# A change to a kernel

A Trainium2 kernel in raw Bass. Each change is traced through the code before it is run; then its result is given, and at the end why.

## The inputs

From the reference program:

~~~python
kernel_name = 'mk_xattn_ffn_d2_seqx_r4_9d0046'
~~~

The reference program's inputs, by name, type and shape:

~~~text
x: float32 [2, 512, 1024]
ctx_4096: float32 [2, 1024, 1024]
L0_xattn_wq: float32 [1024, 1024]
L0_xattn_wk: float32 [256, 1024]
L0_xattn_wv: float32 [256, 1024]
L0_xattn_wo: float32 [1024, 1024]
L0_xattn_ln_w: float32 [1024]
L0_ffn_W_base: float32 [1024, 1024]
L0_ffn_b_base: float32 [1024]
L0_ffn_W_router: float32 [8, 1024]
L0_ffn_A: float32 [8, 16, 1024]
L0_ffn_B: float32 [8, 1024, 16]
L1_xattn_Wq: float32 [1024, 4096]
L1_xattn_Wk: float32 [1024, 512]
L1_xattn_Wv: float32 [1024, 512]
L1_xattn_Wo: float32 [4096, 1024]
L1_ffn_A_w: float32 [512, 1024]
L1_ffn_B_w: float32 [1024, 512]
L1_ffn_Wq_w: float32 [16, 1024]
L1_ffn_keys: float32 [64, 16]
~~~

## The kernel

This version passes the check below. Parts that the changes do not touch are left out, as marked.

~~~python
from contextlib import ExitStack
import concourse.bass as bass
from concourse import mybir
F32 = mybir.dt.float32
F32R = mybir.dt.float32r
ALU = mybir.AluOpType
ACT = mybir.ActivationFunctionType
X = mybir.AxisListType.X
ds = bass.ds
P = 128
B, T, D = 2, 512, 1024
S = 1024
DC = D // P
TT = T // P
H0, KV0, HD0 = 32, 8, 32
R0 = H0 // KV0
# ... lines 17 to 19 left out
C0, C1 = S // P, S1 // P
# ... lines 21 to 35 left out
G_KV0, G_Q0, G_WO0, G_K1, G_A0, G_BASE, G_B0, G_V1 = 0, 8, 16, 24, 32, 33, 41, 42
# ... lines 37 to 41 left out
UT = C0 // 2
GT = R0 * UT
NT0 = KV0 * GT
VR, VW = 2 * HD0, 3 * HD0 + 1
NK0 = 3 * HD0
# ... lines 47 to 49 left out
NACC = 96
# ... lines 51 to 58 left out
NST = len(STAGE)
ST_K0, ST_K1, ST_V1, ST_KV1 = 0, 4, 12, 20
PT1 = 3
# ... lines 62 to 68 stand in the diff
    ctx = ExitStack()
    with ctx:
        def sb(name, shape, dt, stack=ctx):
            return stack.enter_context(nc.sbuf_tensor(name, shape, dt))
        def sem(name):
            return ctx.enter_context(nc.semaphore(name))
        k0s = nc.dram_tensor("k0s", [B, 2, KV0 * HD0, S], F32).ap()
        k1s = nc.dram_tensor("k1s", [B, 2, KV1, P, S1], F32).ap()
        sum0s = nc.dram_tensor("sum0s", [B, KV0, R0 * T], F32).ap()
        inv0s = nc.dram_tensor("inv0s", [B, KV0, R0 * T], F32).ap()
# ... lines 79 to 88 left out
        ah = sb("ah", [P, 2, T], F32R)
        al = sb("al", [P, 2, T], F32R)
        sgh, sgl = ah, al
        ident = sb("ident", [P, P], F32)
# ... lines 93 to 104 left out
        rs = sb("rs", [P, 2, TT, R0], F32)
        rinv = sb("rinv", [P, 2, TT, R0], F32)
        pv = sb("pv", [P, TT, 14], F32)
        m8 = sb("m8", [P, TT, 8], F32)
        rp = sb("rp", [P, TT, 8], F32)
# ... lines 110 to 124 stand in the diff
            v0h = sb("v0h", [P, C0, KV0 * HD0], F32R, part)
            v0l = sb("v0l", [P, C0, KV0 * HD0], F32R, part)
            with ExitStack() as inner:
                ch = sb("ch", [P, DC, S], F32R, inner)
                cl = sb("cl", [P, DC, S], F32R, inner)
                craw = sb("craw", [P, 2, S], F32, inner)
                stx = sb("stx", [P, 4, T], F32R, inner)
            with ExitStack() as inner:
                kp = sb("kp", [P, 3, S], F32R, inner)
                qp = sb("qp", [P, 2, R0, T], F32R, inner)
# ... lines 135 to 143 stand in the diff
            pl1 = sb("pl1", [P, PT1, T], F32R, part)
            k1h = sb("k1h", [P, S1], F32R, part)
            k1l = sb("k1l", [P, S1], F32R, part)
            v1h = sb("v1h", [P, C1, P], F32R, part)
            v1l = sb("v1l", [P, C1, P], F32R, part)
            q1h = sb("q1h", [P, 2, T], F32R, part)
            q1l = sb("q1l", [P, 2, T], F32R, part)
            rb1 = sb("rb1", [P, T], F32, part)
        with ExitStack() as part:
            bias_sb = sb("bias_sb", [P, D], F32, part)
            gwide0 = sb("gwide0", [P, TT, P], F32, part)
            logT = sb("logT", [P, T], F32, part)
        with ExitStack() as part:
# ... lines 157 to 163 left out
        ps = ctx.enter_context(nc.psum_tensor("ps", [P, 8, 512], F32))
# ... lines 165 to 168 left out
        SB0 = 0
        OB0 = (6, 7)
        st_bank = lambda u: 2 + 2 * (u % 2)
# ... lines 172 to 203 left out
        q_packed = [[sem(f"q_packed{i}{j}") for j in range(R0)] for i in range(2)]
        k_packed = [sem(f"k_packed{i}") for i in range(2)]
        kv_landed = sem("kv_landed")
        m_packed = [sem(f"m_packed{i}") for i in range(2)]
        vw_ready = sem("vw_ready")
        ones_laid = sem("ones_laid")
        s0_ready = sem("s0_ready")
# ... lines 211 to 221 stand in the diff
        sum0_stored = [sem(f"sum0_stored{i}") for i in range(2)]
        sum0_landed = sem("sum0_landed")
        inv0_done = sem("inv0_done")
# ... lines 225 to 244 left out
        dve_steps = sem("dve_steps")
# ... lines 246 to 254 left out
        def unit1(b, h, j):
            return b * NU + h * R1 + j
        def tile0(b, g, j, u):
# ... lines 258 to 267 stand in the diff
            return b * H1 + h * R1 + j
        ROUTER, ROUTED, LOW0, GATE0, ZB0, GATE1 = 0, 5, 6, 7, 1, (0, 5, 6, 7)
        NLN, NFP, NFA, NFD = 5, 6, 4, 11
# ... lines 271 to 302 left out
        def _(sp):
            def wait(semaphore, value):
                sp.wait_ge(semaphore, value)
                sp.sem_inc(sp_steps, 1)
# ... lines 307 to 313 left out
            with sp.Fori(0, B) as b:
                def load_g(w, src, cols=D, extra=0):
                    wait(g_lo, b * NG + extra + (w + 1))
                    sp.dma_start(graw[:, w % 2, 0:cols], src).then_inc(g_landed[w % 2], 16)
# ... lines 318 to 320 left out
                def rows(w, c, lo=0, n=D):
                    return w[c * P:(c + 1) * P, lo:lo + n]
# ... lines 323 to 330 left out
                for c in range(DC):
                    load_g(G_KV0 + c, rows(w_kv0, c, 0, 512), 512)
                    load_ctx(0, c)
                    if c == 1:
                        wait(out_stored, b * (TT * 16) + 16)
                        sp.dma_start(x[:, :, :], x_in[ds(b, 1)].rearrange("a (t p) d -> p (a t) d", p=P)).then_inc(x_landed, 16)
                def store(i, acc, dst_h, dst_l):
                    wait(acc_evac, b * NACC + (acc + 2))
                    high, low = stage(i)
                    sp.dma_start(dst_h, high.bitcast(F32)).then_inc(st_done[STAGE[i]], 16)
                    sp.dma_start(dst_l, low.bitcast(F32)).then_inc(st_done[STAGE[i]], 16)
                def wait_stores(first, last):
                    for slot in sorted(set(STAGE[first:last])):
                        wait(*stored(b, max(i for i in range(first, last) if STAGE[i] == slot)))
# ... lines 345 to 348 left out
                def v1_dst(part, c):
                    return v1s[ds(b, 1), part, c].rearrange("a p n -> p (a n)")
                load_g(G_Q0, wq0_tile(0))
                load_g(G_Q0 + 1, wq0_tile(1))
                for i in range(4):
                    store(ST_K0 + i, A_KV0 + i, k0_dst(0, i), k0_dst(1, i))
                load_g(G_Q0 + 2, wq0_tile(2))
                load_g(G_Q0 + 3, wq0_tile(3))
                def pack_k(g):
                    for r in range(3):
                        sp.dma_start(kp[r * HD0:(r + 1) * HD0, g % 3, :].bitcast(F32),
                                     k0s[ds(b, 1), r // 2, g * HD0:(g + 1) * HD0, :].rearrange("a p s -> p (a s)")).then_inc(k_packed[g % 2], 16)
                def pack_q(g, j):
                    for r in range(3):
# ... lines 363 to 372 stand in the diff
                def load_sums(g):
                    wait(sum0_stored[0], sum0_count(b, g, 2))
                    wait(sum0_stored[1], sum0_count(b, g, 3))
                    sp.dma_start(sum0[:, :], sum0s[ds(b, 1), g, :].rearrange("a (p n) -> (a p) n", p=P)).then_inc(sum0_landed, 16)
                def store_inverses(g):
                    wait(inv0_done, b * KV0 + g + 1)
                    sp.dma_start(inv0s[ds(b, 1), g, :].rearrange("a (p n) -> (a p) n", p=P), inv0[:, :]).then_inc(inv0_stored, 16)
                def load_inverses(g):
                    wait(inv0_stored, b * (KV0 * 16) + (g + 1) * 16)
                    if g > 0:
                        wait(act0_done, b * KV0 + g)
                    for j in range(R0):
                        sp.dma_start(rb0[j * HD0:(j + 1) * HD0, :],
                                     inv0s[ds(b, 1), g, j * T:(j + 1) * T].to_broadcast([HD0, T])).then_inc(rb0_landed, 16)
                wait_stores(ST_K0, ST_K1)
                wait(acc_evac, b * NACC + (A_KV0 + 9))
                pack_k(0)
                pack_k(1)
                wait(acc_evac, b * NACC + (A_Q0 + 2))
                for j in range(R0):
                    pack_q(0, j)
                load_g(G_Q0 + 4, wq0_tile(4))
                wait(acc_evac, b * NACC + (A_Q0 + 3))
                for j in range(R0):
                    pack_q(1, j)
                for g in range(5, KV0):
                    load_g(G_Q0 + g, wq0_tile(g))
                load_g(G_WO0, rows(wo0, 0))
# ... lines 401 to 436 stand in the diff
                for c in range(4, DC):
                    load_g(G_WO0 + c, rows(wo0, c))
                    load_ctx(1, c - 2)
                load_ctx(1, 6)
                load_g(G_K1, rows(w_kv1, 0, 0, 512), 512)
                load_ctx(1, 7)
                for c in range(1, DC):
                    load_g(G_K1 + c, rows(w_kv1, c, 0, 512), 512)
                load_g(G_A0, a0.rearrange("(c p) n -> p c n", p=P))
                load_g(G_BASE, rows(wbase, 0))
# ... lines 447 to 455 left out
                def load_k1(h, lo, hi):
                    for part, dst in ((0, k1h), (1, k1l)):
                        sp.dma_start(dst[:, lo:hi].bitcast(F32), k1s[ds(b, 1), part, ds(h, 1), :, lo:hi].rearrange("a h p s -> p (a h s)")).then_inc(kv_landed, 16)
                def load_v1(h, lo, hi):
                    for part, dst in ((0, v1h), (1, v1l)):
                        sp.dma_start(dst[:, lo:hi, :].bitcast(F32), v1s[ds(b, 1), part, lo:hi, :, ds(h * HD1, HD1)].rearrange("a c p n -> p (a c) n")).then_inc(kv_landed, 16)
# ... lines 462 to 482 left out
                def head_weights(h, more):
                    for j in range(1, R1):
                        load_q(head1(b, h, j), wq1_tile(h * R1 + j))
                    for c in range(DC):
                        if c == 4 and more:
                            load_q(head1(b, h + 1, 0), wq1_tile((h + 1) * R1))
                            wait(s_ready, tile1(b, h + 1, 0, 0))
                            load_k1(h + 1, 0, S)
                            load_k1(h + 1, S, S1)
                            wait(p_used, chunk1(b, h + 1, 0, 0) + NUSED)
# ... lines 493 to 498 left out
                for c in range(DC):
                    load_g(G_Z + c, rows(aw, c, 0, N1), N1)
                for c in range(ZB):
                    load_g(G_BW + c, rows(bw, c))
                for t in range(TT):
                    wait(acc_evac, b * NACC + (A_BW + 2 * t + 3))
                    sp.dma_start(out[ds(b, 1), t * P:(t + 1) * P].rearrange("a p d -> p (a d)"), x[:, t, :]).then_inc(out_stored, 16)
            sp.wait_ge(out_stored, B * (TT * 16) + 16)
        @block.tensor
        def _(pe):
            def mm3(o, wh, wl, mh, ml, start, stop, check=True):
                pe.matmul(o, wh, mh, start=start, stop=False, skip_group_check=not check)
                pe.matmul(o, wh, ml, start=False, stop=False, skip_group_check=not check)
                return pe.matmul(o, wl, mh, start=False, stop=stop, skip_group_check=not check)
# ... lines 513 to 519 stand in the diff
                    pe.wait_ge(acc_evac, b * NACC + (n + 1))
                def gemm(w0, extra, acc, chunks, before=None):
                    n = len(chunks)
                    for c in range(n):
                        s = (w0 + c) % 2
                        for wait in chunks[c][0]:
                            wait()
                        pe.wait_ge(g_lo, G(b, w0 + c) + extra)
                        first, last = c == 0, c == n - 1
                        for k in range(8):
                            if first and before is not None:
                                before(k)
                            for o, wh, wl, mh, ml, opens, check in chunks[c][1](c, s, k):
                                mm = mm3(o, wh, wl, mh, ml, first and opens, last, check)
                            if k == 7:
                                mm.then_inc(g_used, 1)
                            elif last:
                                mm.then_inc(acc_done, 1)
                def evacuated(n, extra=0):
                    def wait(k):
                        pe.wait_ge(acc_evac, b * NACC + extra + (n + k + 2))
                    return wait
# ... lines 542 to 553 left out
                def transpose_x(p, before=None):
                    for t in range(TT):
                        pe.wait_ge(xn_ready, b * (4 * TT) + (p * TT + t + 1))
                        for c in range(DC):
                            if t == 0 and before is not None:
                                before(c)
                            tr = pe.transpose(ps[:, c, t * P:(t + 1) * P], xn[:, t, c * P:(c + 1) * P], ident[:, :])
                            if t == TT - 1:
                                tr.then_inc(xt_ready, 1)
                def split_x(p):
                    def wait(c):
# ... lines 565 to 590 stand in the diff
                        if g == 0:
                            split_x(0)(c)
                        w = slice(c * P, (c + 1) * P)
# ... lines 594 to 603 stand in the diff
                        pe.wait_ge(qt_lo, head1(b, h, j) + 1)
                        if j >= 3:
                            pe.wait_ge(rb_done, unit1(b, h, j) - 1)
                    for c in cs:
                        mm = mm3(ps[:, q_bank(j), :], qwh[:, c, :], qwl[:, c, :], xh[:, c, :], xl[:, c, :], c == 0, c == DC - 1)
                    if cs[-1] == DC - 1:
                        mm.then_inc(qt_done, 1)
                def transpose_p(bank, e, c, exps):
                    if c == 0:
                        pe.wait_ge(e_done, exps)
                    for t in range(TT):
                        tr = pe.transpose(ps[:, bank, t * P:(t + 1) * P], e[:, t, c * P:(c + 1) * P], ident[:, :])
                    tr.then_inc(t_ready, 1)
                def broadcast_rinv(bank, src, ready, count, u):
                    pe.wait_ge(ready, count)
                    for t in range(TT):
                        tr = pe.transpose(ps[:, bank, t * P:(t + 1) * P], src(t), ident[:, :])
                    tr.then_inc(rb_ready, 1)
# ... lines 622 to 631 stand in the diff
                                       qp[0:NK0 + 2, g % 2, j, :], start=True, stop=True)
                    mm.then_inc(st_ready, 1)
                def pv0(g, j, u):
                    if u == 0:
# ... lines 636 to 666 stand in the diff
                    def bank(c, s, k):
                        w = slice((k // 2) * P, (k // 2 + 1) * P)
# ... lines 669 to 673 left out
                ring_bank = out_bank(lambda c: ah[:, c % 2, :], lambda c: al[:, c % 2, :])
                def output0_read(k):
                    if k in OB0:
                        pe.wait_ge(o0_free, head0(b, KV0 - 1, 2 + OB0.index(k)) + (H0 + 3))
                gemm(G_WO0, 0, A_WO0, [(split_act(X_WO0 + c), ring_bank) for c in range(DC)], output0_read)
# ... lines 679 to 684 left out
                def router(p):
                    for c in range(DC):
                        split_x(p)(c)
                        mm = mm3(ps[:, ROUTER, :], wrh[:, c, :], wrl[:, c, :], xh[:, c, :], xl[:, c, :], c == 0, c == DC - 1)
                    mm.then_inc(ff_pe, 1)
# ... lines 690 to 692 left out
                for c in range(DC):
                    mm = mm3(ps[:, LOW0, :], wa(gh, c), wa(gl, c), xh[:, c, :], xl[:, c, :], c == 0, c == DC - 1)
                    if c == 1:
                        pe.wait_ge(ff_dve, b * NFD + 1)
                        for t in range(TT):
                            tr = pe.transpose(ps[:, ROUTED, t * P:(t + 1) * P], logT[:, t * P:(t + 1) * P], ident[:, :])
                        tr.then_inc(ff_pe, 1)
                mm.then_inc(g_used, 1)
                def banks0_read(k):
# ... lines 702 to 705 left out
                    if k == GATE0:
                        pe.wait_ge(ff_dve, b * NFD + 3)
                        for t in range(TT):
                            tr = pe.transpose(ps[:, GATE0, t * P:(t + 1) * P], gwide0[:, t, :], ident[:, :])
# ... lines 710 to 726 left out
                with pe.Fori(0, KV1) as h:
                    def scores1(j, t):
# ... lines 729 to 733 left out
                        for k in range(3):
                            m = slice(k * 512, (k + 1) * 512)
                            mm = mm3(ps[:, s_bank(j, t) + k, :], q1h[:, j % 2, w], q1l[:, j % 2, w], k1h[:, m], k1l[:, m], True, True)
# ... lines 737 to 784 left out
                for c in range(DC):
                    s = (G_Z + c) % 2
                    pe.wait_ge(g_lo, G(b, G_Z + c))
                    for k in range(ZB):
                        w = slice(k * P, (k + 1) * P)
                        mm = mm3(ps[:, ZB0 + k, :], gh[:, s, w], gl[:, s, w], xh[:, c, :], xl[:, c, :], c == 0, c == DC - 1)
                    mm.then_inc(g_used, 1)
                    if c == 0:
                        pe.wait_ge(ff_dve, b * NFD + 5)
                        for t in range(TT):
                            mm = pe.matmul(ps[:, ROUTED, t * E1:(t + 1) * E1], q16T[:, t * P:(t + 1) * P], keys_sb[:, :], start=True, stop=True)
                        mm.then_inc(ff_pe, 1)
                    if c == 4:
                        pe.wait_ge(ff_dve, b * NFD + 7)
                        for k in range(ZB):
                            for t in range(TT):
                                tr = pe.transpose(ps[:, GATE1[k], t * P:(t + 1) * P], gwide1[:, t, k * P:(k + 1) * P], ident[:, :])
# ... lines 802 to 806 left out
        def _(sc):
            def hi(o, i, scale=1.0):
                return sc.activation(o, i, ACT.Copy, scale=scale)
# ... lines 810 to 816 left out
            with sc.Fori(0, B) as b:
                def g_split(w, extra=0, slots=0):
# ... lines 819 to 821 left out
                    hi(gh[:, w % 2, 0:n], graw[:, w % 2, 0:n]).then_inc(g_hi, 1)
                def q_split(u):
                    sc.wait_ge(q_landed, u * 16 + 16)
                    sc.wait_ge(qt_done, u + 1)
                    hi(qwh[:, :, :], qraw[:, :, :]).then_inc(q_hi, 1)
                def a_split(c, w, extra=0):
                    sc.wait_ge(g_used, G(b, w - 2) + extra)
                    hi(ah[:, c % 2, :], act[:, c, :]).then_inc(a_hi, 1)
                def evac(k, o, phase, w_last):
                    wait_bank(sc, b, phase, k, w_last)
                    hi(o, ps[:, k, :]).then_inc(ev_hi, 1)
                def xt_split(p):
                    for c in range(DC):
                        sc.wait_ge(xt_ready, b * (4 * DC) + (p * DC + c + 1))
                        hi(xh[:, c, :], ps[:, c, :], lnw_sb[:, c:c + 1] if p == 0 else 1.0).then_inc(xt_hi, 1)
                def ctx_split(pas, c):
                    sc.wait_ge(ctx_landed[c % 2], b * (2 * DC * 8) + (pas * DC // 2 + c // 2 + 1) * 16)
                    hi(ch[:, c, :], craw[:, c % 2, :]).then_inc(ctx_hi, 1)
# ... lines 840 to 843 left out
                for k in range(8):
                    evac(k, stage(ST_K0 + k)[0] if k < 4 else v0h[:, 2 * k - 8:2 * k - 6, :].rearrange("p a n -> p (a n)"), F_KV0, G_KV0 + 7)
                g_split(G_Q0 + 1)
# ... lines 847 to 853 stand in the diff
                    sc.wait_ge(g_used, G(b, G_Q0 + g))
                    hi(qh[:, g, :], ps[:, g, :], SCALE0).then_inc(ev_hi, 1)
                    g_split(G_Q0 + g + 2)
                    if g == 5:
                        split_max0(0)
                def q_evac(h, j, o, scale):
                    sc.wait_ge(qt_done, head1(b, h, j) + 2)
                    hi(o, ps[:, q_bank(j), :], scale).then_inc(qt_hi, 1)
                def exp0(g, j, u):
                    n = tile0(b, g, j, u)
# ... lines 864 to 878 stand in the diff
                    sc.wait_ge(t_ready, n + 1)
                    sc.wait_ge(p_used, n + (1 + NUSED - slots))
                    hi(o[:, slot, :], ps[:, bank, :]).then_inc(p_hi, 1)
                def copy_rb(u, o, bank):
                    sc.wait_ge(rb_ready, u + 1)
                    sc.wait_ge(act_done, u + 1)
# ... lines 885 to 897 stand in the diff
                low_out0(KV0 - 1, R0 - 1)
                for c in range(2, DC):
                    g_split(G_WO0 + c)
                    sc.wait_ge(act0_done, b * KV0 + c + 1)
                    a_split(c, G_WO0 + c)
# ... lines 903 to 915 left out
                sc.activation(ex0[:, :, :], comb[:, :, :], ACT.Exp).then_inc(ff_act, 1)
# ... lines 917 to 992 left out
        def _(po):
            po.sem_inc(g_lo, 2)
            po.sem_inc(q_lo, 1)
            po.sem_inc(lo0_pool, NACC)
            po.memset(neghalf[:, :], -0.5).then_inc(pool_c, 1)
            po.memset(ident[:, :], 0.0).then_inc(pool_c, 1)
            po.wait_ge(pool_c, 2)
            po.affine_select(out=ident[:, :], in_=ident[:, :], compare_op=ALU.not_equal, fill=1.0, base=0,
                             pattern=[[-1, P]], channel_multiplier=1).then_inc(const_ready, 1)
            with po.Fori(0, B) as b:
                def lo(o, i, h):
                    return po.tensor_tensor(o, i, h.bitcast(F32), ALU.subtract)
                def g_split(w, extra=0):
                    po.wait_ge(g_hi, b * NG + extra + (w + 1))
                    n = cols_of(w)
                    s = w % 2
                    lo(gl[:, s, 0:n], graw[:, s, 0:n], gh[:, s, 0:n]).then_inc(g_lo, 1)
                def q_split(u):
                    po.wait_ge(q_hi, u + 1)
                    lo(qwl[:, :, :], qraw[:, :, :], qwh[:, :, :]).then_inc(q_lo, 1)
                def inv_root(i):
                    po.wait_ge(ln_dve, b * NLN + (i + 1))
                    po.tensor_tensor(rstd[:, :], ve[:, :], neghalf[:, :], ALU.pow).then_inc(ln_pool, 1)
                def ctx_split(pas, c):
                    po.wait_ge(ctx_hi, b * (2 * DC) + (pas * DC + c + 1))
                    lo(cl[:, c, :], craw[:, c % 2, :], ch[:, c, :]).then_inc(ctx_lo, 1)
                for c in range(DC):
                    g_split(G_KV0 + c)
                    ctx_split(0, c)
                    if c in (3, 5):
# ... lines 1023 to 1033 stand in the diff
                po.sem_inc(pool_steps, 1)
                po.wait_ge(g_lo, G(b, G_Q0 + 3))
                po.sem_inc(pool_steps, 1)
                po.memset(kp[NK0:NK0 + 2, :, :].bitcast(F32), 1.0).then_inc(ones_laid, 1)
                po.wait_ge(ones_laid, b + 1)
# ... lines 1039 to 1051 stand in the diff
                for g in range(KV0):
                    for j in range(R0):
                        for u in range(UT - 1):
                            lo0(g, j, u)
# ... lines 1056 to 1060 left out
                for c in range(2, DC):
                    g_split(G_WO0 + c)
# ... lines 1063 to 1070 left out
                po.wait_ge(xn_ready, b * (4 * TT) + 2 * TT)
                po.wait_ge(bias_landed, b * 16 + 16)
                for t in range(TT):
                    add = po.tensor_tensor(x[:, t, :], x[:, t, :], bias_sb[:, :], ALU.add)
                add.then_inc(bias_added, 1)
# ... lines 1076 to 1089 left out
        @block.vector
        def _(v):
            v.sem_inc(p_lo, NPT)
# ... lines 1093 to 1100 stand in the diff
            for i in range(8 - TOP0):
                v.memset(pv[:, :, E0 + i:E0 + i + 1], -1.0 - i)
                pad = v.memset(rp[:, :, TOP0 + i:TOP0 + i + 1], -1.0 - i)
# ... lines 1104 to 1109 left out
            with v.Fori(0, B) as b:
                links = [0]
                def link(ins):
# ... lines 1113 to 1115 left out
                    v.sem_inc(dve_steps, 1)
                def lo(o, i, h):
                    return v.tensor_tensor(o, i, h.bitcast(F32), ALU.subtract)
# ... lines 1119 to 1154 left out
                def evac(k, i, o, h):
                    v.wait_ge(ev_hi, b * NEV + (i + 1))
                    lo(o, ps[:, k, :], h).then_inc(acc_evac, 1)
                def add_banks(phase, w_last, ph_extra=0, w_extra=0):
                    for k in range(8):
                        wait_bank(v, b, phase, k, w_last, ph_extra, w_extra)
                        xs = x[:, k // 2, (k % 2) * 512:(k % 2 + 1) * 512]
                        v.tensor_tensor(xs, ps[:, k, :], xs, ALU.add).then_inc(acc_evac, 1)
                def added(n):
                    v.wait_ge(acc_evac, b * NACC + (n + 1))
                def a_split(c, i, extra=0):
                    v.wait_ge(a_hi, b * NA + extra + (i + 1))
                    lo(al[:, c % 2, :], act[:, c, :], ah[:, c % 2, :]).then_inc(a_lo, 1)
                v.wait_ge(x_landed, b * 16 + 16)
                norm(0)
                for k in range(8):
                    if k < 4:
                        evac(k, k, *reversed(stage(ST_K0 + k)))
                    else:
# ... lines 1174 to 1195 stand in the diff
                def p_split(n, bank, o, h, slot):
                    v.wait_ge(p_hi, n + 1)
                    lo(o[:, slot, :], ps[:, bank, :], h[:, slot, :]).then_inc(p_lo, 1)
                def invert(u, o, i, exps):
                    v.wait_ge(e_done, exps)
                    v.reciprocal(o, i).then_inc(rinv_done, 1)
                def scale_out(u, o, rb, n):
# ... lines 1203 to 1212 stand in the diff
                                    ALU.add).then_inc(o0_free, 1)
                def invert0(g):
# ... lines 1215 to 1239 stand in the diff
                invert0(KV0 - 1)
                for c in range(2, DC):
                    a_split(c, X_WO0 + c)
                add_banks(F_WO0, G_WO0 + 7)
# ... lines 1244 to 1286 left out
                with v.Fori(0, KV1) as h:
                    def max1(j, t):
                        v.wait_ge(s_ready, tile1(b, h, j, t) + 1)
                        v.tensor_reduce(nmax[:, j % 2, t:t + 1], ps[:, s_bank(j, t):s_bank(j, t) + 3, :].rearrange("p a n -> p (a n)"), X, ALU.max,
                                        negate=True).then_inc(mx_done, 1)
# ... lines 1292 to 1390 left out
~~~

## The check

Each version is built for the chip and then run in the instruction-level simulator with its race detector on. The run must end, and the outputs must be finite and agree with the reference within bounds. A version can fail by a data race, a semaphore race, a deadlock, NaN or inf, wrong values, a read of memory that it has not written, or a refusal by the build. The simulator fills memory that was never written with NaN and refuses most reads of bytes that still belong to an earlier tile.

## Change 1, to the kernel above

~~~diff
--- before.py
+++ after.py
@@ -62,7 +62,9 @@
 NPT = 3
 NUSED = 4
 KVL = 8 * 16
-LAG0, LAG1 = 3, 2
+LAG0, LAG1 = 4, 2
+RP0, RE0 = 4, 2
+NI0 = 2 * GT + 1
 NDV = 34
 def block_program(nc, x_in, ctxT, w_kv0, w_kv1, wq0, wo0, lnw, wbase, bbase, a0, b0, wr0,
                   wq1, wo1, aw, bw, wr1, keysT, out):
@@ -110,15 +112,17 @@
         mr = sb("mr", [P, TT, 14], F32)
         ex0 = sb("ex0", [P, TT, E0], F32)
         comb = sb("comb", [P, TT, E0], F32)
+        half0 = sb("half0", [P, TT, R0, 2], F32)
         nm0 = sb("nm0", [P, TT, R0], F32)
         sum0 = sb("sum0", [P, R0 * T // P], F32)
         inv0 = sb("inv0", [P, R0 * T // P], F32)
         rb0 = sb("rb0", [P, T], F32)
+        nmh, nml = ah[0:R0, 0, :], al[0:R0, 0, :]
         low0 = qraw[:, :, :].rearrange("p (s a) n -> p s (a n)", s=2)
         t4 = sb("t4", [P, 4, TT], F32)
         with ExitStack() as part:
-            ph0 = sb("ph0", [P, UT, 2 * T], F32R, part)
-            pl0 = sb("pl0", [P, UT, 2 * T], F32R, part)
+            ph0 = sb("ph0", [P, RP0, 2 * T], F32R, part)
+            pl0 = sb("pl0", [P, RP0, 2 * T], F32R, part)
         xh = sb("xh", [P, DC, T], F32R)
         xl = sb("xl", [P, DC, T], F32R)
         with ExitStack() as part:
@@ -135,9 +139,9 @@
                 qh = sb("qh", [P, KV0, T], F32R, inner)
                 ql = sb("ql", [P, KV0, T], F32R, inner)
                 vw = sb("vw", [P, 2, C0, VW + 1], F32R, inner)
-                e0 = sb("e0", [P, UT - 1, 2 * T], F32, inner)
-                nmh = sb("nmh", [R0, T], F32R, inner)
-                nml = sb("nml", [R0, T], F32R, inner)
+                vx = sb("vx", [P, 2, 2, VW + 1], F32, inner)
+                e0 = sb("e0", [P, RE0, 2 * T], F32, inner)
+                ex = sb("ex", [P, 2, 2 * T], F32, inner)
         with ExitStack() as part:
             e1 = sb("e1", [P, 2 * TT, S1], F32, part)
             ph1 = sb("ph1", [P, PT1, T], F32R, part)
@@ -211,11 +215,10 @@
         mx0_done = sem("mx0_done")
         nm_turned = sem("nm_turned")
         nm_hi = sem("nm_hi")
-        nm_lo = sem("nm_lo")
+        nm_found = sem("nm_found")
         st_ready = sem("st_ready")
         exp0_done = sem("exp0_done")
         lo0_pool = sem("lo0_pool")
-        lo0_dve = sem("lo0_dve")
         pv0_done = sem("pv0_done")
         low0_out = sem("low0_out")
         o0_free = sem("o0_free")
@@ -258,10 +261,31 @@
             return b * NT0 + (g * GT + j * UT + u)
         def head0(b, g, j):
             return b * H0 + (g * R0 + j)
-        def pool0(b, g, j, u):
-            return b * (H0 * (UT - 1)) + ((g * R0 + j) * (UT - 1) + u)
-        def turned0(i):
-            return i + i // 3 if i < 12 else GT
+        def pool0(b, n):
+            return b * (H0 * (UT - 1)) + (NACC + n + 1)
+        def item0(b, g, k):
+            return b * (KV0 * NI0) + (g * NI0 + k)
+        def item_bank(g, k):
+            return SB0 + (g * NI0 + k) % 2
+        def split0(g, j, u):
+            return (g * R0 + j) * (UT - 1) + u
+        def ahead0(g, i):
+            if i < 10:
+                q, first, second, third = g + 1, [2 * i + 12], [2 * i + 13], []
+            elif i == 10:
+                return [], [(g + 1, 2 * GT)], [(g + 2, 0)] if g + 2 < KV0 else []
+            else:
+                q = g + 2
+                first, second, third = [([], [1], [2]), ([3], [4], [5]), ([6], [7], []), ([8], [9], []), ([10], [11], [])][i - 11]
+            return [[(q, k) for k in ks] if q < KV0 else [] for ks in (first, second, third)]
+        def early0(n):
+            if n < 2 * GT:
+                return [(0, n)]
+            if n == 2 * GT + 1:
+                return [(0, 2 * GT)]
+            if n == 2 * GT + 3:
+                return [(1, 0)]
+            return [(1, n - 2 * GT - 4)] if n > 2 * GT + 4 else []
         def sum0_count(b, g, j):
             return b * (H0 * 8) + (g * R0 + j) // 2 * 16 + 32
         def head1(b, h, j):
@@ -363,10 +387,9 @@
                         sp.dma_start(qp[r * HD0:(r + 1) * HD0, g % 2, j, :].bitcast(F32),
                                      (qh, ql)[r % 2][j * HD0:(j + 1) * HD0, g, :].bitcast(F32)).then_inc(q_packed[g % 2][j], 16)
                 def pack_max(g):
-                    wait(nm_lo, b * KV0 + g + 1)
-                    for j in range(R0):
-                        for r, row in ((0, nmh), (1, nml)):
-                            sp.dma_start(qp[NK0 + r:NK0 + r + 1, g % 2, j, :].bitcast(F32), row[j:j + 1, :].bitcast(F32)).then_inc(m_packed[g % 2], 16)
+                    wait(mx0_done, item0(b, g, 2 * GT) + 3)
+                    for r, row in ((0, nmh), (1, nml)):
+                        sp.dma_start(qp[NK0 + r:NK0 + r + 1, g % 2, :, :].bitcast(F32), row.bitcast(F32)).then_inc(m_packed[g % 2], 16)
                 def store_sum(g, j):
                     wait(low0_out, head0(b, g, j) + 1)
                     sp.dma_start(sum0s[ds(b, 1), g, j * T:(j + 1) * T], low0[VW - 1:VW, j % 2, :]).then_inc(sum0_stored[j % 2], 16)
@@ -401,36 +424,42 @@
                 pack_max(0)
                 load_g(G_WO0 + 1, rows(wo0, 1))
                 wait(acc_evac, b * NACC + (A_Q0 + 9))
+                def next_q(g, j):
+                    if g + 2 < KV0:
+                        wait(st_ready, tile0(b, g, j, UT - 1) + 1)
+                        pack_q(g + 2, j)
                 for g in range(KV0):
                     more, later = g + 1 < KV0, g + 2 < KV0
+                    if g > 0:
+                        next_q(g - 1, 3)
                     if later:
                         if g > 0:
                             wait(st_ready, tile0(b, g, 0, 0))
                         pack_k(g + 2)
                     if g > 0:
+                        store_sum(g - 1, 2)
+                    next_q(g, 0)
+                    if g > 0:
                         store_sum(g - 1, 3)
                         load_sums(g - 1)
-                    for j in range(R0):
-                        if later:
-                            wait(st_ready, tile0(b, g, j, UT - 1) + 1)
-                            pack_q(g + 2, j)
-                        if j == 2 and g == KV0 - 1:
-                            load_g(G_WO0 + 2, rows(wo0, 2))
-                            load_g(G_WO0 + 3, rows(wo0, 3))
-                        if j == 1 and g > 0:
-                            store_inverses(g - 1)
-                            load_inverses(g - 1)
-                        if j == 2 and more:
-                            store_sum(g, 1)
-                            pack_max(g + 1)
-                            store_sum(g, 2)
-                        elif j in (0, 1, 2) and (j != 1 or not more):
-                            store_sum(g, j)
+                    next_q(g, 1)
+                    if g > 0:
+                        store_inverses(g - 1)
+                        load_inverses(g - 1)
+                    store_sum(g, 0)
+                    if more:
+                        pack_max(g + 1)
+                    else:
+                        load_g(G_WO0 + 2, rows(wo0, 2))
+                        load_g(G_WO0 + 3, rows(wo0, 3))
+                    next_q(g, 2)
+                    store_sum(g, 1)
+                store_sum(KV0 - 1, 2)
                 store_sum(KV0 - 1, 3)
                 load_sums(KV0 - 1)
                 store_inverses(KV0 - 1)
                 load_inverses(KV0 - 1)
-                wait(pv0_done, tile0(b, KV0 - 1, R0 - 1, UT - 1) + (1 + UT))
+                wait(pv0_done, tile0(b, KV0 - 1, R0 - 1, UT - 1) + 1)
                 load_ctx(1, 0)
                 load_ctx(1, 1)
                 sp.dma_start(bias_sb[:, :], bbase.rearrange("(a d) -> a d", a=1).to_broadcast([P, D])).then_inc(bias_landed, 16)
@@ -513,7 +542,6 @@
             pe.sem_inc(g_used, 2)
             pe.sem_inc(p_used, NUSED)
             pe.sem_inc(qt_done, 1)
-            pe.sem_inc(pv0_done, UT)
             pe.wait_ge(const_ready, 3)
             with pe.Fori(0, B) as b:
                 def wait_acc(n):
@@ -565,26 +593,29 @@
                         pe.wait_ge(xt_lo, b * (4 * DC) + (p * DC + c + 1))
                     return wait
                 transpose_x(0, evacuated(A_KV0))
-                def max_scores0(g, i):
-                    j, t = i // TT, i % TT
-                    if t == 0:
+                def max_scores0(g, k):
+                    j, t, half = k // (2 * TT), k // 2 % TT, k % 2
+                    if t == 0 and half == 0:
                         pe.wait_ge(q_packed[g % 2][j], b * (KV0 // 2 * 48) + (g // 2 + 1) * 48)
                         if j == 0:
                             pe.wait_ge(k_packed[g % 2], b * (KV0 // 2 * 48) + (g // 2 + 1) * 48)
                             if g == 0:
                                 wait_acc(A_Q0 + 2)
-                            else:
-                                pe.wait_ge(nm_lo, b * KV0 + g)
-                    pe.wait_ge(mx0_done, b * NT0 + (g * GT + i + 1))
-                    for half in range(2):
-                        mm = pe.matmul(ps[:, SB0 + half, :], qp[0:NK0, g % 2, j, t * P:(t + 1) * P],
-                                       kp[0:NK0, g % 3, half * 512:(half + 1) * 512], start=True, stop=True)
-                    mm.then_inc(s0_ready, 1)
+                    pe.wait_ge(mx0_done, item0(b, g, k) + 1)
+                    pe.matmul(ps[:, item_bank(g, k), :], qp[0:NK0, g % 2, j, t * P:(t + 1) * P],
+                              kp[0:NK0, g % 3, half * 512:(half + 1) * 512], start=True, stop=True).then_inc(s0_ready, 1)
                 def turn_max0(g):
-                    pe.wait_ge(mx0_done, b * NT0 + (g * GT + GT + 1))
+                    pe.wait_ge(mx0_done, item0(b, g, 2 * GT) + 1)
+                    pe.wait_ge(nm_found, b * KV0 + g + 1)
                     for t in range(TT):
-                        tr = pe.transpose(ps[0:R0, SB0, t * P:(t + 1) * P], nm0[:, t, :], ident[:, :])
+                        tr = pe.transpose(ps[0:R0, item_bank(g, 2 * GT), t * P:(t + 1) * P], nm0[:, t, :], ident[:, :])
                     tr.then_inc(nm_turned, 1)
+                def stream0(items):
+                    for g, k in items:
+                        if k < 2 * GT:
+                            max_scores0(g, k)
+                        else:
+                            turn_max0(g)
                 for g in range(KV0):
                     pe.wait_ge(g_lo, G(b, G_Q0 + g))
                     for c in range(DC):
@@ -594,10 +625,8 @@
                         mm = mm3(ps[:, g, :], gh[:, g % 2, w], gl[:, g % 2, w], xh[:, c, :], xl[:, c, :], c == 0, c == DC - 1)
                         if c == DC - 1:
                             mm.then_inc(g_used, 1)
-                        if 2 <= g < 6 and c % 2 == 1:
-                            max_scores0(0, (g - 2) * 4 + c // 2)
-                    if g == 5:
-                        turn_max0(0)
+                        if g >= 2:
+                            stream0(early0((g - 2) * DC + c))
                 def q_project(h, j, cs):
                     if cs[0] == 0:
                         pe.wait_ge(q_lo, head1(b, h, j) + 2)
@@ -622,10 +651,8 @@
                 def scores0(g, j, u):
                     n = tile0(b, g, j, u)
                     if j == 0 and u == 0:
-                        pe.wait_ge(m_packed[g % 2], b * (KV0 // 2 * 128) + (g // 2 + 1) * 128)
+                        pe.wait_ge(m_packed[g % 2], b * (KV0 // 2 * 32) + (g // 2 + 1) * 32)
                     pe.wait_ge(exp0_done, n + GT + 1)
-                    if u == 1:
-                        pe.wait_ge(lo0_dve, head0(b, g, j) + (H0 + 1))
                     for i in range(2):
                         c = 2 * u + i
                         mm = pe.matmul(ps[:, st_bank(u) + i, :], kp[0:NK0 + 2, g % 3, c * P:(c + 1) * P],
@@ -636,31 +663,32 @@
                         pe.wait_ge(o0_free, head0(b, g, j) + (H0 + 1))
                         if j == 0:
                             pe.wait_ge(vw_ready, b * KV0 + g + 1)
+                    o, n = ps[0:VW, OB0[j % 2], :], split0(g, j, u)
                     if u < UT - 1:
-                        pe.wait_ge(lo0_pool, pool0(b, g, j, u) + (NACC + 1))
+                        pe.wait_ge(lo0_pool, pool0(b, n))
                     else:
-                        pe.wait_ge(lo0_dve, head0(b, g, j) + (H0 + 2))
+                        pe.wait_ge(exp0_done, tile0(b, g, j, u) + (GT + 3))
                     for i in range(2):
                         c, m = 2 * u + i, slice(i * T, (i + 1) * T)
-                        pe.matmul(ps[0:VW, OB0[j % 2], :], vw[:, g % 2, c, 0:VW], ph0[:, u, m], start=c == 0, stop=False)
-                        mm = pe.matmul(ps[0:VW, OB0[j % 2], :], vw[:, g % 2, c, 0:VW], pl0[:, u, m], start=False, stop=c == C0 - 1)
+                        if u < UT - 1:
+                            pe.matmul(o, vw[:, g % 2, c, 0:VW], ph0[:, n % RP0, m], start=c == 0, stop=False)
+                            mm = pe.matmul(o, vw[:, g % 2, c, 0:VW], pl0[:, n % RP0, m], start=False, stop=False)
+                        else:
+                            mm = pe.matmul(o, vx[:, g % 2, i, 0:VW], ex[:, j % 2, m], start=False, stop=c == C0 - 1)
                     mm.then_inc(pv0_done, 1)
                 wait_acc(A_Q0 + 8)
                 pe.wait_ge(vw_ready, b * KV0 + 1)
                 pending = []
                 for g in range(KV0):
-                    more = g + 1 < KV0
                     for i in range(GT):
-                        if more and i < 12:
-                            max_scores0(g + 1, turned0(i))
+                        first, second, third = ahead0(g, i) if g + 1 < KV0 else ([], [], [])
+                        stream0(first)
                         scores0(g, i // UT, i % UT)
+                        stream0(second)
                         pending.append((g, i // UT, i % UT))
                         if len(pending) > LAG0:
                             pv0(*pending.pop(0))
-                        if more and i < 12 and i % 3 == 2:
-                            max_scores0(g + 1, turned0(i) + 1)
-                        if more and i == 12:
-                            turn_max0(g + 1)
+                        stream0(third)
                 for step in pending:
                     pv0(*step)
                 def out_bank(sh, sl):
@@ -847,7 +875,7 @@
                 xt_split(0)
                 def split_max0(g):
                     sc.wait_ge(nm_turned, b * KV0 + g + 1)
-                    hi(nmh[:, :], ps[0:R0, SB0, :]).then_inc(nm_hi, 1)
+                    hi(nmh, ps[0:R0, item_bank(g, 2 * GT), :]).then_inc(nm_hi, 1)
                 for i in range(ST_K0, ST_K1):
                     sc.wait_ge(*stored(b, i))
                 for g in range(KV0):
@@ -864,15 +892,21 @@
                     k = st_bank(u)
                     s = ps[:, k:k + 2, :].rearrange("p a n -> p (a n)")
                     sc.wait_ge(st_ready, n + 1)
-                    sc.wait_ge(pv0_done, n + 1)
                     if u < UT - 1:
-                        sc.activation(e0[:, u, :], s, ACT.Exp)
-                        sc.activation(ph0[:, u, :], s, ACT.Exp).then_inc(exp0_done, 1)
+                        m = split0(g, j, u)
+                        if m >= RE0:
+                            sc.wait_ge(lo0_pool, pool0(b, m - RE0))
+                        sc.activation(e0[:, m % RE0, :], s, ACT.Exp)
+                        if m >= RP0:
+                            last = m - RP0
+                            sc.wait_ge(pv0_done, b * NT0 + (last // (UT - 1) * UT + last % (UT - 1) + 1))
+                        sc.activation(ph0[:, m % RP0, :], s, ACT.Exp).then_inc(exp0_done, 1)
                     else:
-                        sc.activation(ph0[:, u, :], s, ACT.Exp)
-                        sc.activation(s, s, ACT.Exp).then_inc(exp0_done, 1)
+                        if g * R0 + j >= 2:
+                            sc.wait_ge(pv0_done, tile0(b, g, j, u) - 2 * UT + 1)
+                        sc.activation(ex[:, j % 2, :], s, ACT.Exp).then_inc(exp0_done, 1)
                 def low_out0(g, j):
-                    sc.wait_ge(pv0_done, tile0(b, g, j, UT - 1) + (1 + UT))
+                    sc.wait_ge(pv0_done, tile0(b, g, j, UT - 1) + 1)
                     sc.wait_ge(sum0_stored[j % 2], sum0_count(b, g, j) - 16)
                     sc.copy(low0[VR:VW, j % 2, :], ps[VR:VW, OB0[j % 2], :]).then_inc(low0_out, 1)
                 def p_split(n, bank, o, slot, slots):
@@ -885,13 +919,13 @@
                     sc.copy(o, ps[:, bank, :]).then_inc(rb_done, 1)
                 for g in range(KV0):
                     for i in range(GT):
+                        if i == 10 and g + 1 < KV0:
+                            split_max0(g + 1)
                         exp0(g, i // UT, i % UT)
                         if i == UT - 1 and g > 0:
                             low_out0(g - 1, R0 - 1)
                         elif i % UT == UT - 1 and i > UT:
                             low_out0(g, i // UT - 1)
-                        if i == 13 and g + 1 < KV0:
-                            split_max0(g + 1)
                 for t in range(2):
                     sc.wait_ge(act0_done, b * KV0 + t + 1)
                     a_split(t, G_WO0 + t)
@@ -1023,11 +1057,12 @@
                         inv_root((c - 3) // 2)
                 def lay_values(g):
                     if g > 1:
-                        po.wait_ge(pv0_done, tile0(b, g - 1, 0, 0) + UT)
+                        po.wait_ge(pv0_done, tile0(b, g - 1, 0, 0))
                         po.sem_inc(pool_steps, 1)
                     own = slice(g * HD0, (g + 1) * HD0)
                     po.tensor_copy(vw[:, g % 2, :, 0:HD0], v0h[:, :, own].bitcast(F32))
-                    po.tensor_copy(vw[:, g % 2, :, VR:VR + HD0], v0l[:, :, own].bitcast(F32)).then_inc(vw_ready, 1)
+                    po.tensor_copy(vw[:, g % 2, :, VR:VR + HD0], v0l[:, :, own].bitcast(F32))
+                    po.tensor_tensor(vx[:, g % 2, :, 0:HD0], v0h[:, C0 - 2:C0, own].bitcast(F32), v0l[:, C0 - 2:C0, own].bitcast(F32), ALU.add).then_inc(vw_ready, 1)
                 for w in range(G_Q0, G_Q0 + 4):
                     g_split(w)
                 po.wait_ge(ev_hi, b * NEV + (V_Q0 + 1))
@@ -1039,13 +1074,16 @@
                 po.sem_inc(pool_steps, 1)
                 po.memset(vw[:, :, :, HD0:VR].rearrange("p a c n -> p (a c) n").bitcast(F32), 0.0)
                 po.memset(vw[:, :, :, VW - 1:VW + 1].rearrange("p a c n -> p (a c) n").bitcast(F32), 1.0)
+                po.memset(vx[:, :, :, HD0:VW - 1].rearrange("p a c n -> p (a c) n"), 0.0)
+                po.memset(vx[:, :, :, VW - 1:VW + 1].rearrange("p a c n -> p (a c) n"), 1.0)
                 lay_values(0)
                 lay_values(1)
                 for w in range(G_Q0 + 4, G_WO0 + 2):
                     g_split(w)
                 def lo0(g, j, u):
+                    n = split0(g, j, u)
                     po.wait_ge(exp0_done, tile0(b, g, j, u) + (GT + 3))
-                    lo(pl0[:, u, :], e0[:, u, :], ph0[:, u, :]).then_inc(lo0_pool, 1)
+                    lo(pl0[:, n % RP0, :], e0[:, n % RE0, :], ph0[:, n % RP0, :]).then_inc(lo0_pool, 1)
                 def scale0(g):
                     po.wait_ge(rb0_landed, b * (KV0 * 64) + (g + 1) * 64)
                     po.tensor_tensor(act[:, g, :], act[:, g, :], rb0[:, :], ALU.mult).then_inc(act0_done, 1)
@@ -1093,8 +1131,7 @@
             v.sem_inc(acc_evac, 1)
             v.sem_inc(act_done, 1)
             v.sem_inc(qt_lo, 1)
-            v.sem_inc(mx0_done, 1)
-            v.sem_inc(lo0_dve, H0 + 1)
+            v.sem_inc(mx0_done, 2)
             v.sem_inc(o0_free, H0 + 2)
             v.memset(wrh[:, :, :].bitcast(F32), 0.0).then_inc(dve_c, 1)
             v.memset(wrl[:, :, :].bitcast(F32), 0.0).then_inc(dve_c, 1)
@@ -1174,22 +1211,33 @@
                         w = slice(2 * k - 8, 2 * k - 6)
                         evac(k, k, v0l[:, w, :].rearrange("p a n -> p (a n)"), v0h[:, w, :].rearrange("p a n -> p (a n)"))
                 xt_split(0)
-                def max0(g, i):
-                    j, t = i // TT, i % TT
-                    v.wait_ge(s0_ready, b * NT0 + (g * GT + i + 1))
-                    v.tensor_reduce(nm0[:, t, j:j + 1], ps[:, SB0:SB0 + 2, :].rearrange("p a n -> p (a n)"), X, ALU.max,
-                                    negate=True).then_inc(mx0_done, 1)
+                def max0(g, k):
+                    j, t, half = k // (2 * TT), k // 2 % TT, k % 2
+                    v.wait_ge(s0_ready, b * (2 * NT0) + (g * 2 * GT + k + 1))
+                    v.tensor_reduce(half0[:, t, j, half:half + 1], ps[:, item_bank(g, k), :], X, ALU.max).then_inc(mx0_done, 1)
+                def join_max0(g):
+                    v.wait_ge(mx0_done, item0(b, g, 2 * GT) + 2)
+                    v.sem_inc(dve_steps, 1)
+                    v.tensor_reduce(nm0[:, :, :], half0[:, :, :, :], X, ALU.max, negate=True).then_inc(nm_found, 1)
                 def split_max0(g):
                     v.wait_ge(nm_hi, b * KV0 + g + 1)
-                    lo(nml[:, :], ps[0:R0, SB0, :], nmh[:, :]).then_inc(nm_lo, 1)
+                    lo(nml, ps[0:R0, item_bank(g, 2 * GT), :], nmh).then_inc(mx0_done, 1)
+                def stream0(items):
+                    for g, k in items:
+                        if k < 2 * GT:
+                            if k == 1 and g > 0:
+                                split_max0(g - 1)
+                            max0(g, k)
+                        if k == 2 * GT - 1:
+                            join_max0(g)
+                        if k == 2 * GT and g == KV0 - 1:
+                            split_max0(g)
                 for g in range(KV0):
                     v.wait_ge(ev_hi, b * NEV + (V_Q0 + g + 1))
                     scaled_lo(ql[:, g, :], ps[:, g, :], SCALE0, qh[:, g, :]).then_inc(acc_evac, 1)
-                    if 1 <= g < 5:
-                        for i in range(4):
-                            max0(0, (g - 1) * 4 + i)
-                    if g == 5:
-                        split_max0(0)
+                    if 1 <= g < KV0 - 1:
+                        for c in range(DC):
+                            stream0(early0((g - 1) * DC + c))
                 def q_evac(i, j, o, scale, h):
                     v.wait_ge(qt_hi, i + 1)
                     scaled_lo(o, ps[:, q_bank(j), :], scale, h).then_inc(qt_lo, 1)
@@ -1203,10 +1251,6 @@
                     v.wait_ge(p_used, n + (1 + NUSED))
                     v.wait_ge(rb_done, u + 2)
                     v.tensor_tensor(o, ps[:, PVB, :], rb, ALU.mult).then_inc(act_done, 1)
-                def lo0(g, j):
-                    k = st_bank(UT - 1)
-                    v.wait_ge(exp0_done, tile0(b, g, j, UT - 1) + (GT + 3))
-                    lo(pl0[:, UT - 1, :], ps[:, k:k + 2, :].rearrange("p a n -> p (a n)"), ph0[:, UT - 1, :]).then_inc(lo0_dve, 1)
                 def fold0(g, j):
                     v.wait_ge(low0_out, head0(b, g, j) + 1)
                     v.tensor_tensor(act[j * HD0:(j + 1) * HD0, g, :], ps[0:HD0, OB0[j % 2], :], low0[VR:VR + HD0, j % 2, :],
@@ -1215,25 +1259,16 @@
                     v.wait_ge(sum0_landed, b * (KV0 * 16) + (g + 1) * 16)
                     v.reciprocal(inv0[:, :], sum0[:, :]).then_inc(inv0_done, 1)
                 for g in range(KV0):
-                    more = g + 1 < KV0
                     for i in range(GT):
-                        if more and i < 12:
-                            max0(g + 1, turned0(i))
-                        if i == 0 and g > 0:
-                            lo0(g - 1, R0 - 1)
-                        elif i % UT == 0 and i > 0:
-                            lo0(g, i // UT - 1)
-                        if more and i < 12 and i % 3 == 2:
-                            max0(g + 1, turned0(i) + 1)
+                        if g + 1 < KV0:
+                            for items in ahead0(g, i):
+                                stream0(items)
                         if i == UT - 1 and g > 0:
                             fold0(g - 1, R0 - 1)
                         elif i % UT == UT - 1 and i > UT:
                             fold0(g, i // UT - 1)
                         if i == 8 and g > 0:
                             invert0(g - 1)
-                        if more and i == 13:
-                            split_max0(g + 1)
-                lo0(KV0 - 1, R0 - 1)
                 for t in range(2):
                     a_split(t, X_WO0 + t)
                 fold0(KV0 - 1, R0 - 1)
~~~

### Trace

1. Hunks in order.
- Constants: LAG0 becomes 4, RP0=4, RE0=2, NI0=2*GT+1=33 (UT=4, GT=16).
- SBUF: half0, vx and ex are new. e0 goes from 3 to 2 slots, and ph0/pl0 stay at 4 slots. nmh/nml become views of ah/al.
- Semaphores: nm_lo becomes nm_found, and lo0_dve goes.
- Helpers: pool0 is recounted; item0, item_bank, split0, ahead0 and early0 are added.
- SP: pack_max makes two DMAs waiting on mx0_done; the per-group sequence is reordered around next_q.
- PE: half-row max items in bank SB0 + index%2; scores0 and pv0 waits; the last u uses vx and ex.
- ACT: nmh from item_bank, exp0 rings, split_max0 moved to i==10.
- Pool: lay_values fills vx, lo0 uses rings.
- DVE: mx0_done starts at 2; max0, join_max0 and split_max0 run through stream0; lo0 is removed.

2. Space. e0 loses 4096 bytes per partition and ex adds 8192. nmh/nml lose 4096, vx adds 2*2*98*4 = 1568 and half0 adds 128. The net growth is about 1.7 KB in differing stacks. The total cannot be formed from the printed lines.

3. Is the pack_max shape legal? The destination is qp[96:97, g%2, :, :], which is 1x4x512, and the source is 4x512. The passing load_g(G_A0, a0.rearrange("(c p) n -> p c n")) already pairs a 2-D destination with a 3-D source of equal count. Element order agrees here too, row j to slot j. m_packed gets 2*16 = 32 per group, matching the 32 in scores0.

4. Does the ah/al aliasing collide with staged K stores? ACT runs `sc.wait_ge(*stored(b, i))` over ST_K0..ST_K1 before any split_max0, and DVE writes nml only after nm_hi. Later, split_max0(g+1) follows exp0(g,9). That follows scores0(g), which waited for m_packed of g, so the old DMAs have finished. This closes.

5. Ring e0. Split m waits for pool0(b, m-2), so Pool has finished m-2. lo0_pool starts at NACC=96, and 32 heads*3 = 96 per batch matches pool0.

Ring ph0. Split m waits for pv0_done of split m-4. For m=4, last=0 and the wait is b*NT0+1, the first pv0. The removed initial UT is also removed from every printed pv0_done wait.

Ring ex. The wait tile0-2*UT+1 names the pv0 two heads earlier, which is the same slot j%2.

6. Could LAG0=4 hang? scores0(n) needs exp n-2. That exp needs the pv0 of the fourth split back, at latest tile n-7, while PE has already issued up to n-5. No cycle arises.

The removed lo0_dve wait guarded a DVE read of the score bank. That read is gone, and exp0_done n+GT+1 covers the ACT read.

7. New operands. vx columns 0:32 hold high plus low, 32:96 hold zero, 96:98 hold one. pv0 uses 0:97, so the sum row is included. vx is written by Pool before vw_ready, which the pv0 at u=0 waits for. Its reuse waits for pv0_done through group g-2. Pool touches SBUF only here.

8. Now mx0_done, which starts at 2. PE runs item index n after `pe.wait_ge(mx0_done, item0(b, g, k) + 1)`, so it needs n-1 increments. The intention is that items 0..n-2 are released, item n-2 being the last user of the same bank. For n=2 one increment is needed, max0(0,0), which is correct. For (0,31), 30 increments mean max0 0..29, also correct.

9. What is the increment order around the turn? DVE's stream0 has
`if k == 1 and g > 0: split_max0(g - 1)` and then `max0(g, k)`.
At k=0 there is no split. DVE increments therefore run max0(0,0..31), then max0(1,0), then split_max0(0), then max0(1,1). The indices are: turn (0,32)=32, (1,0)=33, (1,1)=34. The split releasing index 32 comes after the increment of index 33.

10. Does PE's wait for (1,1) cover the split? Its value is item0(0,1,1)+1 = 35, which is 33 increments. The 32 max0 of group 0 plus max0(1,0) make 33. The wait can be met before split_max0(0). Item (1,1) writes bank SB0+34%2 = SB0+0; the turn is in SB0+32%2 = SB0+0, the same bank and quadrant.

11. Is that closed by another line? PE issues the turn at early0(33) (g=6, c=1), (1,0) at 35 and (1,1) at 37 (g=6, c=5). Group 6 waits for g_lo of G_Q0+6, whose ACT split is issued in ACT's loop trip 4. `if g == 5: split_max0(0)` comes later on ACT. The other PE wait there is q_packed/k_packed at k=0 of group 1, which does not involve nm_hi. max0(1,0) depends only on s0_ready. So neither the ACT read `hi(nmh, ps[0:R0, item_bank...])` nor the DVE read in split_max0 is ordered before PE's overwrite. The Trainium skill says two engines on the same bank and quadrant at once is an error, and that only a semaphore orders them.

12. The same count on SP: pack_max(g) waits for item0(b,g,32)+3, for g=0 the value 35, again 33 increments. max0(1,0) meets it, while split_max0(0), which writes nml, is the 34th. The DMA of nml may start before, or during, the DVE write. For g=KV0-1 the split comes at k==2*GT with no later max0, so only that group is right.

13. A middle group repeats it. For g=3, increments before split(3) are 32*4 + 3 splits + max0(4,0) = 132 = 33*4, exactly what (4,1) and pack_max(3) need. For join_max0(g) the count 33g+32 does include split(g-1), so that wait is sound.

14. Weighing. mx0_done increments come from one in-order queue, so this is not an ambiguous semaphore; the wait value is one short of the event needed. Timing may often give the right bytes, but the PSUM overwrite and the nml DMA are unordered in groups 0 to 6 on every schedule. No certain earlier fault appears in the printed lines. The forecast is a data race, first in group 0, on the nml rows or on the turn bank.

Verdict before the run: it fails with a data race (chance of passing: 7 in 100).

### Result

The version failed with a data race.

~~~text
PsumBankConflict: PSUM bank conflict (core 0): PE WRITE(ps) and the earlier Activation READ(ps) both use PSUM bank 0, partitions 0-31, and nothing orders them: the earlier instruction is Activation instruction #49 and engine PE is only synchronized with Activation instructions through #47.
Prior Instruction I-9532 : ACT Activation wait:S[nm_turned]>=R[Activation_tmp_9529] out=[dt.float32r@ah_set:[[1024, 4], [1, 512]]] in=[dt.float32@ps_set:[[4096, 4], [1, 512]], 0, 1, 0] func=ActivationFunctionType.Copy  update:S[nm_hi]++1
Current Instruction I-2866 :  PE Matmult wait:S[mx0_done]>=R[PE_tmp_2863] out=[dt.float32@ps_set:[[4096, 128], [1, 512]]] in=[dt.float32r@kp_set+1536:[[3072, 96], [1, 512]], dt.float32r@qp_set+2048:[[4096, 96], [1, 128]]] start_tensor_calc=True stop_tensor_calc=True tile_size=(128, 128) tile_position=(0, 0)  update:S[s0_ready]++1
~~~

## Trying a fix

Step 10 found this: bank 0, `kp_set+1536` and `qp_set+2048` identify item (1,1), whose `mx0_done` wait leaves Activation #49, the `nm_hi` copy, unordered beyond #47. The split must increment before `max0(g + 1, 0)`; reordering `stream0` also mends `pack_max`, in every group.

~~~diff
--- before.py
+++ after.py
@@ -1226,5 +1226,5 @@
                     for g, k in items:
                         if k < 2 * GT:
-                            if k == 1 and g > 0:
+                            if k == 0 and g > 0:
                                 split_max0(g - 1)
                             max0(g, k)
~~~

The split becomes increment 33 of group 0, which item (1,1) and `pack_max(0)` both await; later groups add 33 each. The turn's own waits are for `nm_found` and earlier `mx0_done` increments, and the ACT copy comes before `exp0` at i == 10, so DVE waiting earlier closes no visible cycle. Totals and space stay unchanged. What remains is a second fault hidden in the rings, the mixed F32 accumulation or left-out Pool lines; passing is more likely than not. Chance of passing: 82 in 100.

The patched version passed the check.

The run confirms that with `k == 0` the split is counted before item (1,1) and `pack_max(0)`; the patched version was not run on a chip. This cures the fault. It gives up the overlap of `max0(g + 1, 0)` with the ACT copy; PE's and SP's waits were another place. Corrections: `pack_max` needed mending in groups 0 to 6 only, and `if g == 5: split_max0(0)` places group 0's copy.

## Why change 1 failed

The deciding rule, from the Trainium skill's PSUM page, is that a semaphore must order two engines on one bank and quadrant. Before the change `nm_lo` did so: PE waited for `b * KV0 + g` of it and `pack_max` for `b * KV0 + g + 1`. On a chip accesses that meet raise an error and can read wrong data, and PE could overwrite the maxima first.

The trace in hindsight. The forecast was right. Steps 9 and 10 decided it, and step 12 carried the same count to SP.

Step 11 is false in "max0(1,0) depends only on s0_ready". DVE issues it in its trip g=5 at c=3 (`early0(35)`), behind `v.wait_ge(ev_hi, b * NEV + (V_Q0 + g + 1))`, which ACT's `hi(qh[:, g, :]` of that trip meets. ACT issues `split_max0(0)` after that, so the finding stands; this is likely why the message orders PE through ACT #47 but not #49.

The message settles the turn bank. Step 12's early `nml` DMA was not reported, but its count of 33 is right, and in the patched version the 33rd increment is the split itself.

To carry over. When one counting semaphore carries increments from several kinds of step, write out the order in which they are issued and check that each wait's count includes the very increment it needs, above all where one step is deferred past its index.
